# A change to a kernel

A Trainium2 kernel in raw Bass. Each change is traced through the code before it is run; then its result is given, and at the end why.

## The inputs

From the reference program:

~~~python
kernel_name = 'mk_flamingo_gated_d1_seqx_r4_42acc5'
~~~

The reference program's inputs, by name, type and shape:

~~~text
x: float32 [4, 512, 512]
ctx_1024: float32 [4, 512, 256]
g_xattn: float32 [1]
g_ffn: float32 [1]
L0_xattn_in_proj_w: float32 [512, 256]
L0_xattn_conv_w: float32 [512, 1, 4]
L0_xattn_conv_b: float32 [512]
L0_xattn_x_proj_w: float32 [48, 512]
L0_xattn_dt_proj_w: float32 [512, 16]
L0_xattn_dt_proj_b: float32 [512]
L0_xattn_A_log: float32 [512, 16]
L0_xattn_D: float32 [512]
L0_ffn_w_gate: float32 [2048, 512]
L0_ffn_w_up: float32 [2048, 512]
L0_ffn_w_down: float32 [512, 2048]
~~~

## The kernel

This version passes the check below.

~~~python
from contextlib import ExitStack
import concourse.bass as bass
from concourse import mybir
F32 = mybir.dt.float32
BF16 = mybir.dt.bfloat16
FP8 = mybir.dt.float8e4
ALU = mybir.AluOpType
ACT = mybir.ActivationFunctionType
AX = mybir.AxisListType.X
P = 128
BATCH, L, D = 4, 512, 512
DC = 256
NS = 16
RANK = 16
TAPS = 4
F = 2048
NT = D // P
UNITS = BATCH * NT
KC = DC // P
NPROJ = RANK + 2 * NS
GW = 256
FC = F // GW
FK = F // P
WCH = 2048
NW = D * F // P // WCH
LN_EPS, RMS_EPS, Q_EPS = 1e-5, 1e-6, 1e-5
MAGIC = 1.5 * 2.0 ** 23
CH = 2
NCH = NS // CH
NDB = 4
NPR = 4
DK = 3
VE, RR, NMR, M2, REC, XS, CS, CC, SS, MSQ, RH, F1, M3, REC2, FAC, OSC, MH = range(17)
LEAD = 32
class Chain:
    def __init__(self, eng, sem, base, lead=0, apart=None):
        self.eng, self.sem, self.at, self.apart = eng, sem, base + lead, apart
    def do(self, ins):
        ins.then_inc(self.sem, 1)
        self.at = self.at + 1
    def settle(self):
        self.eng.wait_ge(self.sem, self.at)
        if self.apart is not None and not isinstance(self.at, int):
            self.apart(self.eng)
    def step(self, ins):
        self.do(ins)
        self.settle()
def build(nc, x, ctxT, g_x, g_f, w_in, w_conv, b_conv, w_xp, w_dt, b_dt, a_log, d_skip, w_gate, w_up, w_down,
          b_rows, out):
    with ExitStack() as stack:
        def sb(name, shape, dt=F32):
            return stack.enter_context(nc.sbuf_tensor(name, shape, dt))
        def ps(name, shape, dt=F32):
            return stack.enter_context(nc.psum_tensor(name, shape, dt))
        def sem(name):
            return stack.enter_context(nc.semaphore(name))
        dt_all = sb("dt_all", [P, UNITS, L])
        x1 = dt_all[:, :, :].rearrange("p s (t c) -> p s t c", t=NT)
        u2_all = sb("u2_all", [P, UNITS, L])
        wq_gu = sb("wq_gu", [P, NT, FC, 2, GW], FP8)
        wq_dn = sb("wq_dn", [P, FK, D], FP8)
        ident = sb("ident", [P, P])
        ident_b = sb("ident_b", [P, P], BF16)
        ones = sb("ones", [P, P])
        neg_half = sb("neg_half", [P, UNITS])
        a_raw = sb("a_raw", [P, NT, NS])
        a_neg = sb("a_neg", [P, UNITS, NS])
        d_raw = sb("d_raw", [P, NT])
        d_half = sb("d_half", [P, UNITS])
        gates = sb("gates", [P, 2])
        tgate = sb("tgate", [P, 2])
        w_sum = sb("w_sum", [P, 3 * NW])
        w_mean = sb("w_mean", [P, 3])
        w_inv = sb("w_inv", [P, 3])
        k_gate = sb("k_gate", [P, 1])
        k_prod = sb("k_prod", [P, 1])
        k_out = sb("k_out", [P, 1])
        z_mv = sb("z_mv", [P, UNITS, 2])
        z_rstd = sb("z_rstd", [P, UNITS])
        z_nmr = sb("z_nmr", [P, UNITS])
        xdT = sb("xdT", [P, BATCH, NT, NPROJ])
        c_cur = sb("c_cur", [P, NT, NS])
        zn = sb("zn", [P, L])
        zt = sb("zt", [P, L])
        szT = sb("szT", [P, NT * P])
        st_x = sb("st_x", [P, UNITS, 6])
        w_xp_sb = sb("w_xp_sb", [P, NT, NPROJ])
        w_cv = sb("w_cv", [P, NT, TAPS])
        b_cv = sb("b_cv", [P, NT])
        b_bc = sb("b_bc", [P, NS, L])
        area_f = sb("area_f", [P, NW * WCH])
        area_s = sb("area_s", [P, 10752])
        def carve(area, at, cols, dt=F32):
            v = area[:, at:at + cols]
            return v if dt == F32 else v.bitcast(dt)
        h_buf = carve(area_f, 0, F)
        hq = carve(area_f, 2048, F // 2, BF16)
        hqT = carve(area_f, 3072, F // 2, BF16).rearrange("p (k t) -> p k t", t=P)
        t_buf = [carve(area_f, 4096 + GW * i, GW) for i in range(2)]
        xn = carve(area_f, 5120, D)
        xq = carve(area_f, 5632, D // 2, BF16)
        xqT = carve(area_f, 5888, D // 2, BF16).rearrange("p (k t) -> p k t", t=P)
        o_buf = [carve(area_f, 6144 + D * i, D) for i in range(2)]
        st6 = carve(area_f, 7168, 6)
        mv = carve(area_f, 7176, 2)
        sm = carve(area_f, 7184, 32)
        db = [carve(area_s, 1024 * i, 1024).rearrange("p (n l) -> p n l", n=CH) for i in range(NDB)]
        h_st = [carve(area_s, 4096 + L * i, L) for i in range(2)]
        p_st = [carve(area_s, 5120 + L * i, L) for i in range(NPR)]
        du = [carve(area_s, 7168 + L * i, L) for i in range(2)]
        du_skip = carve(area_s, 8192, L)
        xz = [carve(area_s, 8704 + L * i, L) for i in range(2)]
        xr = [carve(area_s, 9728 + L * i, L) for i in range(2)]
        stage = [b_bc[:, :, :].rearrange("p n l -> p (n l)"), area_f[:, :], area_f[:, :]]
        ctx_sb = carve(area_s, 0, 4096).rearrange("p (k b l) -> p k b l", k=KC, b=BATCH)
        xc = [carve(area_s, 4096 + L * i, L) for i in range(NT)]
        xb = [carve(area_s, 8704 + L * i, L) for i in range(NT)]
        th = [zn[:, :], zt[:, :], szT[:, :], carve(area_s, 7680, L)]
        w_in_sb = carve(area_s, 6144, 1024).rearrange("p (k e) -> p k e", k=KC)
        w_dt_sb = carve(area_s, 7168, 512)
        xd = carve(area_s, 7680, 512)
        dtl = carve(area_s, 8192, 512)
        l_buf = [carve(area_s, L * i, L) for i in range(NT)]
        d_buf = [carve(area_s, L * (NT + i), L) for i in range(NT)]
        pA = ps("pA", [P, 2, 512])
        pC = ps("pC", [P, 2, 512])
        pY = ps("pY", [P, 512])
        pG = [ps("pG0", [P, 512]), ps("pG1", [P, 512])]
        pT = ps("pT", [P, 512])
        pTb = pT[:, :].bitcast(BF16)
        px = [pA[:, 0, :], pA[:, 1, :], pC[:, 0, :], pC[:, 1, :]]
        pv = [pG[0][:, :], pG[1][:, :], pA[:, 0, :], pA[:, 1, :]]
        names = """tick c_small c_ctx c_x c_w c_bst c_g0 c_g1 c_g2
                   k_const k_acc k_tap k_conv k_th k_u k_px k_xdp k_xd k_tr k_xdT k_v k_av k_e k_ln k_d1 k_mx k_c k_dt
                   k_st k_zs k_a
                   k_abs k_ws k_wm k_p1 k_p2 k_p3
                   d_xz0 d_xz1 d_xr0 d_xr1 d_bbc0 d_bbc1 d_bbc2 d_bbc3 d_out0 d_out1
                   s_ccur s_exp s_dbu s_scan s_mul s_cb s_ytr s_du s_skip s_zn s_zt s_sz s_szp s_szT s_y s_x1
                   f_bn f_rr f_nm f_xn f_xs f_xm f_xq f_xqp f_xqT f_gu f_t f_a f_h f_sq f_mh f_rh f_hs f_hm f_hq
                   f_hqp f_hqT f_dn f_o""".split()
        S = {n: sem(n) for n in names}
        prime_by = {
            "sp": "c_bst d_out0 d_out1",
            "pe": "s_cb s_ytr s_szp k_tr",
            "gp": "s_dbu s_x1 s_sz k_conv",
            "act": "s_zn s_szT f_hqT k_xd k_xdT",
            "dve": "k_tap k_u k_mx k_dt s_scan s_mul s_y f_h f_o f_xq f_hq f_nm f_hs",
        }
        primed = " ".join(prime_by.values()).split()
        block = stack.enter_context(nc.Block())
        def alone(eng):
            eng.sem_inc(S["tick"], 1)
        def w(eng, name, value):
            if isinstance(value, int) and value <= 0:
                return
            eng.wait_ge(S[name], value + (LEAD if name in primed else 0))
            if not isinstance(value, int) and eng is nc.gpsimd:
                alone(eng)
        def prime(eng, text):
            for name in text.split():
                eng.sem_inc(S[name], LEAD)
        def chain(eng, name, base):
            return Chain(eng, S[name], base, LEAD if name in primed else 0)
        def inc(ins, name):
            ins.then_inc(S[name], 1)
        def phase1_done(eng):
            w(eng, "k_dt", UNITS)
            w(eng, "k_p3", NW)
        def ternary(m, c):
            return wq_gu[:, c, :, m, :] if m < 2 else wq_dn[:, NT * c:NT * c + NT, :]
        def as_ternary(m, v):
            return v.rearrange("p (c f) -> p c f", f=GW if m < 2 else D)
        def raw(m, c):
            return stage[m][:, c * WCH:(c + 1) * WCH] if isinstance(c, int) else stage[m][:, bass.ds(c * WCH, WCH)]
        abs_out = wq_dn[:, 0:2 * NT, :].rearrange("p k d -> p (k d)").bitcast(BF16)
        W_STEPS = {
            0: {0: [("sum", 1)], 1: [("mean", 1)], **{4 + 2 * c: [("p1", (1, c))] for c in range(NW)}},
            1: {2 * c: [("p3", (1, c))] for c in range(NW)},
            2: {**{1 + 2 * c: [("abs", (2, c))] for c in range(NW)}, 10: [("sum", 2)], 12: [("mean", 2)]},
            3: {**{2 * c: [("p1", (2, c))] for c in range(NW)}, **{8 + 2 * c: [("p3", (2, c))] for c in range(NW)}},
        }
        for s, c in [(0, c) for c in range(NW)]:
            W_STEPS[0].setdefault(6 + 2 * c, []).append(("p2", (1, c)))
            W_STEPS[3].setdefault(3 + 2 * c, []).append(("p2", (2, c)))
        def merged(s, slots, tables):
            steps = {}
            for t in tables:
                for n, fs in t.items():
                    steps.setdefault(n, []).extend(fs)
            if isinstance(s, int):
                for n, fs in W_STEPS.get(s, {}).items():
                    for name, arg in fs:
                        if name in slots:
                            steps.setdefault(n, []).append(lambda f=slots[name], a=arg: f(a))
            return steps
        @block.sync
        def _(sp):
            prime(sp, prime_by["sp"])
            for b in range(BATCH):
                sp.dma_start(ctx_sb[:, :, b, :], ctxT[b].rearrange("(k p) l -> p k l", p=P)).then_inc(S["c_ctx"], 16)
                if b == 0:
                    sp.dma_start(w_in_sb, w_in.rearrange("(k p) e -> p k e", p=P)).then_inc(S["c_small"], 16)
                    sp.dma_start(w_cv[:, :, :], w_conv).then_inc(S["c_small"], 16)
                    sp.dma_start(b_cv[:, :], b_conv).then_inc(S["c_small"], 16)
            sp.dma_start(stage[0].rearrange("p (k f) -> p k f", k=NT), w_gate.rearrange("(k p) f -> p k f", p=P)).then_inc(S["c_g0"], 16)
            one = lambda v: v.rearrange("(a n) -> a n", a=1)
            for dst, src in ((w_xp_sb[:, :, :], w_xp.rearrange("(t p) n -> p t n", p=P)), (w_dt_sb[0:RANK, :], w_dt),
                             (w_dt_sb[RANK:RANK + 1, :], one(b_dt)), (a_raw[:, :, :], a_log), (d_raw[:, :], d_skip),
                             (gates[:, 0:1], one(g_x).partition_broadcast(P)), (gates[:, 1:2], one(g_f).partition_broadcast(P))):
                sp.dma_start(dst, src).then_inc(S["c_w"], 16)
            sp.dma_start(dt_all[:, :, :], x.rearrange("b (t p) f -> p (b t) f", p=P)).then_inc(S["c_x"], 16)
            sp.dma_start(stage[1].rearrange("p (k f) -> p k f", k=NT), w_up.rearrange("(k p) f -> p k f", p=P)).then_inc(S["c_g1"], 16)
            with sp.Fori(0, BATCH) as b:
                w(sp, "k_xd", 2 * b + 2)
                sp.dma_start(b_rows[bass.ds(b, 1), :, :].rearrange("a n l -> (a n) l"), xd[RANK:RANK + NS, :]).then_inc(S["c_bst"], 16)
            phase1_done(sp)
            w(sp, "c_bst", 16 * BATCH)
            def at(t, b):
                return t[b] if isinstance(b, int) else t[bass.ds(b, 1)].rearrange("a l d -> (a l) d")
            def load_unit(r, k):
                s = NT * r + k
                w(sp, "s_zn", s - 1)
                w(sp, "s_x1", s - 1)
                xb, t, j = at(x, r), k % NT, k % 2
                sp.dma_start(xz[j], xb[t * P:(t + 1) * P, :]).then_inc(S[f"d_xz{j}"], 16)
                sp.dma_start(xr[j].rearrange("p (t c) -> p t c", t=NT),
                             xb[:, t * P:(t + 1) * P].rearrange("(t p) c -> p t c", p=P)).then_inc(S[f"d_xr{j}"], 16)
            def load_b(r):
                for q in range(4):
                    if not (isinstance(r, int) and r == 0):
                        w(sp, "s_dbu", (r * NT - 1) * NCH + 2 * q + 2)
                    sp.dma_start(b_bc[:, 4 * q:4 * q + 4, :], at(b_rows, r)[4 * q:4 * q + 4, :].partition_broadcast(P)).then_inc(S[f"d_bbc{q}"], 16)
            def store(r, k):
                t = NT * r + k
                if isinstance(t, int) and t < 0:
                    return
                while k < 0:
                    r, k = r - 1, k + NT
                w(sp, "f_o", t + 1)
                sp.dma_start(at(out, r)[k * P:(k + 1) * P, :], o_buf[k % 2]).then_inc(S[f"d_out{k % 2}"], 16)
            def span(r):
                for k in range(-1, NT - 1):
                    load_unit(r, k + 1)
                    if k == -1:
                        load_b(r)
                    store(r, k - 5)
            load_b(0)
            load_unit(0, 0)
            load_unit(0, 1)
            load_unit(0, 2)
            w(sp, "k_p3", 2 * NW)
            sp.dma_start(stage[2].rearrange("p (k d) -> p k d", k=FK), w_down.rearrange("(k p) d -> p k d", p=P)).then_inc(S["c_g2"], 16)
            load_unit(0, 3)
            span(1)
            with sp.Fori(2, BATCH) as r:
                span(r)
            for k in range(-2, NT):
                store(BATCH - 1, k)
            for j in range(2):
                w(sp, f"d_out{j}", 16 * UNITS // 2)
        @block.tensor
        def _(pe):
            prime(pe, prime_by["pe"])
            w(pe, "k_const", 6)
            w(pe, "c_small", 48)
            w(pe, "c_ctx", 16 * BATCH)
            with pe.Fori(0, BATCH) as b:
                for t in range(NT):
                    w(pe, "k_tap", 4 * (2 * b + t // 2) - 4)
                    for k in range(KC):
                        mm = pe.matmul(px[t], w_in_sb[:, k, t * P:(t + 1) * P],
                                       ctx_sb[:, k, bass.ds(b, 1), :].rearrange("p a l -> p (a l)"),
                                       start=(k == 0), stop=(k == KC - 1))
                    inc(mm, "k_px")
            def w_total(m):
                w(pe, "k_abs", NW * m + NW)
                bank = (pC[:, 0, :], pG[1][:, :], pG[0][:, :])[m]
                inc(pe.matmul(bank[:, 0:NW], ones[:, :], w_sum[:, NW * m:NW * m + NW], start=True, stop=True), "k_ws")
            w_total(0)
            w(pe, "c_w", 7 * 16)
            with pe.Fori(0, BATCH) as b:
                w(pe, "k_u", NT * b + NT)
                for k in range(NT):
                    mm = pe.matmul(pY[0:NPROJ, :], w_xp_sb[:, k, :], _row(u2_all, b * NT + k), start=(k == 0), stop=(k == NT - 1))
                inc(mm, "k_xdp")
                w(pe, "k_xd", 2 * b + 2)
                alone(pe)
                for k in range(NT):
                    mm = pe.transpose(pT[:, k * NPROJ:(k + 1) * NPROJ], xd[0:NPROJ, k * P:(k + 1) * P], ident[0:NPROJ, 0:NPROJ])
                inc(mm, "k_tr")
                for t in range(NT):
                    i = b * NT + t
                    w(pe, "k_mx", i - 3)
                    inc(pe.matmul(pv[t], w_dt_sb[0:RANK + 1, t * P:(t + 1) * P], dtl[0:RANK + 1, :],
                                  start=True, stop=True), "k_v")
            phase1_done(pe)
            def c_bcast(s, n):
                if n == 0:
                    w(pe, "s_ccur", s + 1)
                w(pe, "s_mul", s * NS + n - 1)
                for k in range(NT):
                    mm = pe.transpose(pC[:, n % 2, k * P:(k + 1) * P], c_cur[:, k, n:n + 1].to_broadcast([P, P]), ident[:, :])
                inc(mm, "s_cb")
            def y_sum(n, src):
                for k in range(NT):
                    mm = pe.matmul(pY[:, k * P:(k + 1) * P], src[:, k * P:(k + 1) * P], ident[:, :], is_transpose=True,
                                   start=(n == 0 and k == 0), stop=(n == NS and k == NT - 1), skip_group_check=True)
                inc(mm, "s_ytr")
            def z_transpose(s, done):
                w(pe, "s_sz", s + 1)
                w(pe, "f_o", done)
                for i, src in enumerate((zt, zn)):
                    for k in range(NT):
                        mm = pe.matmul(pT[:, k * P:(k + 1) * P], src[:, k * P:(k + 1) * P], ident[:, :], is_transpose=True,
                                       start=(i == 0 and k == 0), stop=(i == 1 and k == NT - 1), skip_group_check=True)
                inc(mm, "s_szp")
            def first_half(t, scans):
                def xq_tr():
                    w(pe, "f_xq", t + 1)
                    w(pe, "s_szT", scans)
                    w(pe, "f_o", t - 1)
                    for k in range(NT):
                        mm = pe.transpose(pTb[:, k * P:(k + 1) * P], xq[:, k * P:(k + 1) * P], ident_b[:, :])
                    inc(mm, "f_xqp")
                def gate_up(c):
                    if c == 0:
                        w(pe, "f_xqT", t + 1)
                    w(pe, "f_h", FC * t + c - 1)
                    alone(pe)
                    for k in range(NT):
                        mm = pe.matmul(pG[c % 2][:, :], xqT[:, k, :], wq_gu[:, k, c, :, :].rearrange("p m f -> p (m f)"),
                                       start=(k == 0), stop=(k == NT - 1))
                    inc(mm, "f_gu")
                steps = {6 + c: [lambda c=c: gate_up(c)] for c in range(FC)}
                steps[5] = [xq_tr]
                return steps
            def second_half(t, tiles):
                def hq_tr(half):
                    if half == 0:
                        w(pe, "f_hq", t + 1)
                        w(pe, "f_xqT", tiles)
                    else:
                        w(pe, "f_hqT", 2 * t + 1)
                    for k in range(FK // 2):
                        kk = half * (FK // 2) + k
                        mm = pe.transpose(pTb[:, k * P:(k + 1) * P], hq[:, kk * P:(kk + 1) * P], ident_b[:, :])
                    inc(mm, "f_hqp")
                def down(part):
                    if part == 0:
                        w(pe, "f_hqT", 2 * t + 2)
                        alone(pe)
                    for k in range(part * DK, min(part * DK + DK, FK)):
                        mm = pe.matmul(pT[:, :], hqT[:, k, :], wq_dn[:, k, :], start=(k == 0), stop=(k == FK - 1))
                    if part * DK + DK >= FK:
                        inc(mm, "f_dn")
                steps = {6: [lambda: hq_tr(0)], 7: [lambda: hq_tr(1)]}
                for part in range(-(-FK // DK)):
                    steps[8 + part] = [lambda part=part: down(part)]
                return steps
            def unit(s, j, t1, t2):
                tables = [{3: [lambda: z_transpose(s, 0 if t2 is None else t2)]}]
                if t1 is not None:
                    tables.append(first_half(t1, s + 1))
                if t2 is not None:
                    tables.append(second_half(t2, t2 + 2))
                steps = merged(s, {"sum": w_total}, tables)
                for n in range(NS + 1):
                    if n < NS:
                        c_bcast(s, n)
                    if n >= 1:
                        if n == 1:
                            w(pe, "s_y", s)
                        w(pe, "s_mul", s * NS + n)
                        y_sum(n - 1, p_st[(n - 1) % NPR])
                    for f in steps.get(n, []):
                        f()
                w(pe, "s_skip", s + 1)
                y_sum(NS, du_skip)
            _units(pe, unit)
            _flush(pe, lambda t: first_half(t, UNITS), lambda t, more: second_half(t, t + 2 if more else UNITS))
        @block.gpsimd
        def _(gp):
            prime(gp, prime_by["gp"])
            inc(gp.memset(ident[:, :], 0.0), "k_const")
            inc(gp.memset(ones[:, :], 1.0), "k_const")
            inc(gp.memset(neg_half[:, :], -0.5), "k_const")
            w(gp, "k_const", 3)
            inc(gp.affine_select(out=ident[:, :], in_=ident[:, :], compare_op=ALU.not_equal, fill=1.0, base=0,
                                 pattern=[[-1, P]], channel_multiplier=1), "k_const")
            w(gp, "k_const", 4)
            inc(gp.tensor_copy(ident_b[:, :], ident[:, :]), "k_const")
            inc(gp.memset(dtl[0:32, :], 1.0), "k_const")
            with gp.Fori(0, BATCH) as b:
                for t in range(NT):
                    w(gp, "k_tap", 4 * (2 * b + t // 2) + 3 + t % 2)
                    w(gp, "k_acc", 2 * (b * NT + t) + 2)
                    inc(gp.tensor_tensor(xc[t][:, 1:L], xc[t][:, 1:L], xb[t][:, 1:L], ALU.add), "k_conv")
            with gp.Fori(0, BATCH) as b:
                for t in range(NT):
                    i = b * NT + t
                    w(gp, "k_d1", i + 1)
                    inc(gp.tensor_tensor(d_buf[t], _row(dt_all, i), d_buf[t], ALU.subtract), "k_c")
            w(gp, "k_st", 2 * UNITS)
            zc = chain(gp, "k_zs", 0)
            zc.step(gp.tensor_scalar(z_rstd[:, :], z_mv[:, :, 1], LN_EPS, None, ALU.add))
            zc.step(gp.tensor_tensor(z_rstd[:, :], z_rstd[:, :], neg_half[:, :], ALU.pow))
            zc.step(gp.tensor_tensor(z_nmr[:, :], z_mv[:, :, 0], z_rstd[:, :], ALU.mult))
            zc.step(gp.tensor_scalar(z_nmr[:, :], z_nmr[:, :], -1.0, None, ALU.mult))
            phase1_done(gp)
            def residual(s, j):
                w(gp, "s_y", s + 1)
                w(gp, f"d_xr{j}", (s // 2) * 16 + 16)
                inc(gp.tensor_tensor(_row(dt_all, s), szT[:, :], xr[j], ALU.add), "s_x1")
            def z_gate(s):
                w(gp, "s_zt", s + 1)
                inc(gp.tensor_tensor(zt[:, :], zt[:, :], zn[:, :], ALU.mult), "s_sz")
            def x_rstd(t):
                w(gp, "f_bn", 3 * t + 3)
                w(gp, "f_xn", t)
                inc(gp.tensor_tensor(sm[:, RR:RR + 1], sm[:, VE:VE + 1], neg_half[:, 0:1], ALU.pow), "f_rr")
            def h_rstd(t):
                w(gp, "f_mh", 3 * t + 3)
                inc(gp.tensor_tensor(sm[:, RH:RH + 1], sm[:, MSQ:MSQ + 1], neg_half[:, 0:1], ALU.pow), "f_rh")
            def unit(s, j, t1, t2):
                w(gp, "s_dbu", s * NCH - NCH)
                inc(gp.tensor_tensor(du[j], _row(dt_all, s), _row(u2_all, s), ALU.mult), "s_du")
                w(gp, "s_du", s + 1)
                for c in range(NCH):
                    if c % 2 == 0:
                        w(gp, f"d_bbc{c // 2}", (s // NT) * 16 + 16)
                    w(gp, "s_scan", s * NS + CH * (c - NDB) + CH)
                    inc(gp.tensor_tensor(db[c % NDB], du[j].rearrange("p (a l) -> p a l", a=1).to_broadcast([P, CH, L]),
                                         b_bc[:, CH * c:CH * c + CH, :], ALU.mult), "s_dbu")
                    if c == 2 and not (isinstance(s, int) and s == 0):
                        residual(s - 1, 1 - j)
                    if c == 3:
                        if t1 is not None:
                            x_rstd(t1)
                        if t2 is not None:
                            h_rstd(t2)
                        z_gate(s)
            _units(gp, unit)
            residual(UNITS - 1, 1)
            _flush(gp, lambda t: {1: [lambda: x_rstd(t)]}, lambda t, more: {1: [lambda: h_rstd(t)]})
        @block.scalar
        def _(act):
            prime(act, prime_by["act"])
            def w_abs(m, c, chunk, dst):
                inc(act.activation(dst, chunk, ACT.Abs, accum_out=w_sum[:, NW * m + c:NW * m + c + 1] if isinstance(c, int)
                                   else w_sum[:, bass.ds(c + NW * m, 1)], saturate=False), "k_abs")
            def w_scale(m, chunk):
                inc(act.activation(chunk, chunk, ACT.Copy, scale=w_inv[:, m:m + 1], bias=MAGIC), "k_p1")
            w(act, "c_small", 48)
            def conv_starts(b, q):
                for t in (2 * q, 2 * q + 1):
                    i = b * NT + t
                    w(act, "k_px", i + 1)
                    w(act, "k_u", i - 3)
                    inc(act.activation(xc[t], px[t], ACT.Identity, scale=w_cv[:, t, TAPS - 1:TAPS], bias=b_cv[:, t:t + 1]), "k_acc")
                    inc(act.activation(xb[t][:, 1:L], px[t][:, 0:L - 1], ACT.Copy, scale=w_cv[:, t, TAPS - 2:TAPS - 1]), "k_acc")
            def silu_tanhs(b, q):
                for t in (2 * q, 2 * q + 1):
                    w(act, "k_conv", b * NT + t + 1)
                    inc(act.activation(th[t], xc[t], ACT.Tanh, scale=0.5), "k_th")
            def gate_sum(b):
                w(act, "k_abs", b)
                w_abs(0, b, raw(0, b), abs_out)
            _pairs(act, conv_starts, silu_tanhs)
            w(act, "c_g0", 16)
            for b in range(BATCH):
                gate_sum(b)
            w(act, "c_w", 7 * 16)
            inc(act.activation(a_raw[:, :, :], a_raw[:, :, :], ACT.Exp), "k_a")
            inc(act.activation(tgate[:, :], gates[:, :], ACT.Tanh), "k_a")
            w(act, "k_const", 6)
            w(act, "k_wm", 3)
            w(act, "c_g1", 16)
            with act.Fori(0, BATCH) as b:
                w(act, "k_xdp", b + 1)
                w(act, "c_bst", 16 * b)
                inc(act.activation(xd[0:NPROJ, :], pY[0:NPROJ, :], ACT.Copy, scale=0.5), "k_xd")
                inc(act.activation(dtl[0:RANK, :], pY[0:RANK, :], ACT.Copy, scale=0.5), "k_xd")
                w_scale(0, raw(0, b))
                w(act, "k_tr", b + 1)
                inc(act.activation(xdT[:, bass.ds(b, 1), :, :].rearrange("p a t n -> p (a t n)"), pT[:, 0:NT * NPROJ],
                                   ACT.Copy, scale=0.5), "k_xdT")
                w(act, "k_st", NT * b + NT)
                for t in range(NT):
                    i = b * NT + t
                    w(act, "k_v", i + 1)
                    alone(act)
                    inc(act.activation(_row(dt_all, i), pv[t], ACT.Abs), "k_av")
                for t in range(NT):
                    i = b * NT + t
                    w(act, "k_av", i + 1)
                    alone(act)
                    inc(act.activation(_row(dt_all, i), _row(dt_all, i), ACT.Exp, scale=-1.0), "k_e")
                for t in range(NT):
                    i = b * NT + t
                    w(act, "k_e", i + 1)
                    w(act, "k_dt", i - 3)
                    alone(act)
                    inc(act.activation(l_buf[t], _row(dt_all, i), ACT.Ln, bias=1.0), "k_ln")
                w(act, "k_abs", NW + b)
                w_abs(1, b, raw(1, b), abs_out)
            phase1_done(act)
            w(act, "k_xdT", BATCH)
            w(act, "k_a", 3)
            w(act, "k_zs", 4)
            def p1(mc):
                w(act, "k_wm", 3 * mc[0] + 3)
                w(act, "k_ws", mc[0] + 1)
                w_scale(mc[0], raw(*mc))
            def p3(mc):
                w(act, "k_p2", NW * mc[0] + mc[1] + 1)
                inc(act.activation(ternary(*mc), as_ternary(mc[0], raw(*mc)), ACT.Copy, bias=-MAGIC, saturate=False), "k_p3")
            def absolute(mc):
                w(act, "c_g2", 16)
                w(act, "k_abs", NW * mc[0] + mc[1])
                w_abs(mc[0], mc[1], raw(*mc), abs_out)
            def first_half(t):
                def norm():
                    w(act, "f_nm", t + 1)
                    w(act, "f_xq", t)
                    inc(act.activation(xn.rearrange("p (a c) -> p a c", a=NT), _tile(x1, t), ACT.Identity, scale=sm[:, RR:RR + 1],
                                       bias=sm[:, NMR:NMR + 1]), "f_xn")
                def scale_x():
                    w(act, "f_xs", 6 * t + 4)
                    inc(act.activation(xn, xn, ACT.Copy, scale=sm[:, XS:XS + 1], bias=MAGIC), "f_xm")
                def copy_xqT():
                    w(act, "f_xqp", t + 1)
                    inc(act.activation(xqT, pTb[:, 0:D].rearrange("p (k t) -> p k t", t=P), ACT.Copy), "f_xqT")
                def gate_tanh(c):
                    w(act, "f_gu", FC * t + c + 1)
                    w(act, "f_h", FC * t + c - 1)
                    inc(act.activation(t_buf[c % 2], pG[c % 2][:, 0:GW], ACT.Tanh, scale=sm[:, CS:CS + 1]), "f_t")
                steps = {6 + c: [lambda c=c: gate_tanh(c)] for c in range(FC)}
                steps.update({2: [norm], 3: [scale_x], 5: [copy_xqT]})
                return steps
            def second_half(t):
                def squares():
                    w(act, "f_h", FC * t + FC)
                    inc(act.activation(hq, h_buf, ACT.Square, accum_out=sm[:, SS:SS + 1]), "f_sq")
                def scale_h():
                    w(act, "f_hs", 5 * t + 4)
                    inc(act.activation(h_buf, h_buf, ACT.Copy, scale=sm[:, FAC:FAC + 1], bias=MAGIC), "f_hm")
                def copy_hqT(half):
                    w(act, "f_hqp", 2 * t + half + 1)
                    inc(act.activation(hqT[:, half * (FK // 2):(half + 1) * (FK // 2), :],
                                       pTb.rearrange("p (k t) -> p k t", t=P), ACT.Copy), "f_hqT")
                return {0: [squares], 2: [scale_h], 6: [lambda: copy_hqT(0)], 7: [lambda: copy_hqT(1)]}
            def unit(s, j, t1, t2):
                def exponential(n):
                    w(act, "s_scan", s * NS + n - 1)
                    inc(act.activation(pA[:, n % 2, :], _row(dt_all, s), ACT.Exp,
                                       scale=a_neg[:, bass.ds(s, 1), n:n + 1].rearrange("p a n -> p (a n)")), "s_exp")
                def z_norm():
                    w(act, f"d_xz{j}", (s // 2) * 16 + 16)
                    w(act, "s_szp", s)
                    inc(act.activation(zn[:, :], xz[j], ACT.Identity, scale=z_rstd[:, bass.ds(s, 1)],
                                       bias=z_nmr[:, bass.ds(s, 1)]), "s_zn")
                    w(act, "s_zn", s + 1)
                    inc(act.activation(zt[:, :], zn[:, :], ACT.Tanh, scale=0.5), "s_zt")
                def z_copy():
                    w(act, "s_szp", s + 1)
                    w(act, "s_x1", s)
                    inc(act.activation(szT[:, :], pT[:, :], ACT.Copy, scale=tgate[:, 0:1]), "s_szT")
                def skip():
                    w(act, "s_ytr", (NS + 1) * s)
                    inc(act.activation(du_skip, _row(u2_all, s), ACT.Copy, scale=d_half[:, bass.ds(s, 1)]), "s_skip")
                tables = [{0: [z_norm], 4: [z_copy], 14: [skip]}]
                if t1 is not None:
                    tables.append(first_half(t1))
                if t2 is not None:
                    tables.append(second_half(t2))
                steps = merged(s, {"p1": p1, "p3": p3, "abs": absolute}, tables)
                exponential(0)
                w(act, "s_cb", s * NS)
                inc(act.activation(c_cur[:, :, :], xdT[:, bass.ds(s // NT, 1), :, RANK + NS:NPROJ].rearrange("p a t n -> p (a t) n"),
                                   ACT.Copy), "s_ccur")
                for n in range(NS):
                    if n + 1 < NS:
                        exponential(n + 1)
                    for f in steps.get(n, []):
                        f()
            _units(act, unit)
            _flush(act, first_half, lambda t, more: second_half(t))
        @block.vector
        def _(dve):
            prime(dve, prime_by["dve"])
            w(dve, "c_small", 48)
            def taps(b, q):
                tc = chain(dve, "k_tap", 4 * (2 * b + q))
                for lag in (2, 3):
                    for t in (2 * q, 2 * q + 1):
                        if lag == 2:
                            w(dve, "k_acc", 2 * (b * NT + t) + 2)
                        else:
                            w(dve, "k_tap", 4 * (2 * b + q) + 1 + t % 2)
                        v = xb[t][:, lag:L]
                        tc.do(dve.scalar_tensor_tensor(out=v, in0=px[t][:, 0:L - lag], scalar=w_cv[:, t, TAPS - 1 - lag:TAPS - lag],
                                                       in1=v, op0=ALU.mult, op1=ALU.add))
            def silus(b, q):
                for t in (2 * q, 2 * q + 1):
                    i = b * NT + t
                    w(dve, "k_th", i + 1)
                    inc(dve.scalar_tensor_tensor(out=_row(u2_all, i), in0=th[t], scalar=1.0, in1=xc[t],
                                                 op0=ALU.add, op1=ALU.mult), "k_u")
            _pairs(dve, taps, silus)
            def w_means(m):
                mc = chain(dve, "k_wm", 3 * m)
                w(dve, "k_ws", m + 1)
                bank = (pC[:, 0, :], pG[1][:, :], pG[0][:, :])[m]
                mc.step(dve.tensor_reduce(w_mean[:, m:m + 1], bank[:, 0:NW], AX, ALU.add))
                mc.step(dve.tensor_scalar(w_mean[:, m:m + 1], w_mean[:, m:m + 1], 1.0 / (F * D), Q_EPS, ALU.mult, ALU.max))
                mc.step(dve.reciprocal(w_inv[:, m:m + 1], w_mean[:, m:m + 1]))
                if m == 1:
                    inc(dve.tensor_scalar(k_gate[:, :], w_mean[:, 0:1], 0.5 / 127.0, None, ALU.mult), "k_a")
                    inc(dve.tensor_scalar(k_prod[:, :], w_mean[:, 0:1], 0.5 / 127.0 ** 2, w_mean[:, 1:2], ALU.mult, ALU.mult), "k_a")
                if m == 2:
                    inc(dve.tensor_scalar(k_out[:, :], w_mean[:, 2:3], 1.0 / 127.0, tgate[:, 1:2], ALU.mult, ALU.mult), "k_a")
            def w_clip(chunk):
                inc(dve.tensor_scalar(chunk, chunk, MAGIC - 1.0, MAGIC + 1.0, ALU.max, ALU.min), "k_p2")
            w_means(0)
            w(dve, "k_a", 2)
            for b in range(BATCH):
                dve.tensor_scalar(a_neg[:, b * NT:(b + 1) * NT, :], a_raw[:, :, :], -1.0, None, ALU.mult)
                dve.tensor_scalar(d_half[:, b * NT:(b + 1) * NT], d_raw[:, :], 0.5, None, ALU.mult)
            inc(dve.tensor_scalar(tgate[:, 0:1], tgate[:, 0:1], 0.5, None, ALU.mult), "k_a")
            w(dve, "c_x", 16)
            with dve.Fori(0, BATCH) as b:
                for t in range(NT):
                    inc(dve.bn_stats(st_x[:, bass.ds(b * NT + t, 1), :].rearrange("p a v -> p (a v)"), _row(dt_all, b * NT + t)), "k_st")
                for t in range(NT):
                    i = b * NT + t
                    w(dve, "k_e", i + 1)
                    w(dve, "k_dt", i - 3)
                    inc(dve.tensor_scalar(d_buf[t], _row(dt_all, i), 1.0, -1.0, ALU.add, ALU.add), "k_d1")
                for t in range(NT):
                    i = b * NT + t
                    w(dve, "k_ln", i + 1)
                    inc(dve.scalar_tensor_tensor(out=l_buf[t], in0=pv[t], scalar=0.0, in1=l_buf[t],
                                                 op0=ALU.max, op1=ALU.add), "k_mx")
                for t in range(NT):
                    i = b * NT + t
                    w(dve, "k_mx", i + 1)
                    w(dve, "k_c", i + 1)
                    inc(dve.tensor_tensor(_row(dt_all, i), l_buf[t], d_buf[t], ALU.add), "k_dt")
                w(dve, "k_p1", b + 1)
                w_clip(raw(0, b))
            w(dve, "k_st", UNITS)
            for i in range(UNITS):
                inc(dve.bn_aggr(z_mv[:, i, :], st_x[:, i, :]), "k_st")
            w(dve, "k_p2", NW)
            dve.tensor_scalar(wq_gu[:, :, :, 0, :].rearrange("p k c f -> p (k c) f"), as_ternary(0, stage[0]), -MAGIC, None,
                              ALU.add, saturate=False).then_inc(S["k_p3"], NW)
            phase1_done(dve)
            w(dve, "k_a", 3)
            def p2(mc):
                w(dve, "k_p1", NW * mc[0] + mc[1] + 1)
                w_clip(raw(*mc))
            col = lambda i: sm[:, i:i + 1]
            def first_half(t):
                def stats():
                    bc = chain(dve, "f_bn", 3 * t)
                    w(dve, "s_x1", (t // NT) * NT + NT)
                    w(dve, "f_rr", t)
                    bc.step(dve.bn_stats(st6, _tile(x1, t)))
                    alone(dve)
                    bc.step(dve.bn_aggr(mv, st6))
                    bc.do(dve.tensor_scalar(col(VE), mv[:, 1:2], 1.0 + RMS_EPS, RMS_EPS * LN_EPS, ALU.mult, ALU.add))
                def nmr():
                    w(dve, "f_rr", t + 1)
                    inc(dve.tensor_scalar(col(NMR), mv[:, 0:1], -1.0, col(RR), ALU.mult, ALU.mult), "f_nm")
                def scales():
                    w(dve, "f_xn", t + 1)
                    xc_ = chain(dve, "f_xs", 6 * t)
                    xc_.step(dve.tensor_reduce(col(M2), xn, AX, ALU.max, apply_absolute_value=True))
                    xc_.step(dve.tensor_scalar(col(M2), col(M2), Q_EPS, None, ALU.max))
                    xc_.step(dve.reciprocal(col(REC), col(M2)))
                    xc_.step(dve.tensor_scalar(col(XS), col(REC), 127.0, None, ALU.mult))
                    xc_.step(dve.tensor_scalar(col(CS), col(M2), k_gate[:, :], None, ALU.mult))
                    xc_.step(dve.tensor_scalar(col(CC), col(M2), k_prod[:, :], col(M2), ALU.mult, ALU.mult))
                def x_round():
                    w(dve, "f_xm", t + 1)
                    inc(dve.tensor_scalar(xq, xn, -MAGIC, None, ALU.add), "f_xq")
                def products(c):
                    w(dve, "f_t", FC * t + c + 1)
                    tb, bank = t_buf[c % 2], pG[c % 2]
                    inc(dve.scalar_tensor_tensor(out=tb, in0=tb, scalar=1.0, in1=bank[:, 0:GW], op0=ALU.add, op1=ALU.mult), "f_a")
                    w(dve, "f_a", FC * t + c + 1)
                    inc(dve.tensor_tensor(h_buf[:, c * GW:(c + 1) * GW], tb, bank[:, GW:2 * GW], ALU.mult), "f_h")
                steps = {7 + c: [lambda c=c: products(c)] for c in range(FC)}
                steps.update({1: [stats], 2: [nmr], 3: [scales], 4: [x_round]})
                return steps
            def second_half(t, j):
                def h_max():
                    hc = chain(dve, "f_mh", 3 * t)
                    w(dve, "f_h", FC * t + FC)
                    hc.step(dve.tensor_reduce(col(MH), h_buf, AX, ALU.max, apply_absolute_value=True))
                def mean_sq():
                    hc = chain(dve, "f_mh", 3 * t + 1)
                    w(dve, "f_sq", t + 1)
                    hc.step(dve.tensor_scalar(col(MSQ), col(SS), col(CC), col(CC), ALU.mult, ALU.mult))
                    hc.do(dve.tensor_scalar(col(MSQ), col(MSQ), 1.0 / F, RMS_EPS, ALU.mult, ALU.add))
                def scales():
                    w(dve, "f_rh", t + 1)
                    hc = chain(dve, "f_hs", 5 * t)
                    hc.step(dve.tensor_scalar(col(F1), col(CC), col(RH), None, ALU.mult))
                    hc.step(dve.tensor_scalar(col(M3), col(MH), col(F1), Q_EPS, ALU.mult, ALU.max))
                    hc.step(dve.reciprocal(col(REC2), col(M3)))
                    hc.step(dve.tensor_scalar(col(FAC), col(REC2), 127.0, col(F1), ALU.mult, ALU.mult))
                    hc.step(dve.tensor_scalar(col(OSC), col(M3), k_out[:, :], None, ALU.mult))
                def h_round():
                    w(dve, "f_hm", t + 1)
                    inc(dve.tensor_scalar(hq, h_buf, -MAGIC, None, ALU.add), "f_hq")
                def output():
                    w(dve, "f_dn", t + 1)
                    w(dve, f"d_out{j}", (t // 2) * 16)
                    inc(dve.scalar_tensor_tensor(out=o_buf[j].rearrange("p (a c) -> p a c", a=NT),
                                                 in0=pT[:, :].rearrange("p (a c) -> p a c", a=NT), scalar=col(OSC),
                                                 in1=_tile(x1, t), op0=ALU.mult, op1=ALU.add), "f_o")
                return {0: [h_max], 1: [mean_sq], 2: [scales], 4: [h_round], 15: [output]}
            def unit(s, j, t1, t2):
                tables = []
                if t1 is not None:
                    tables.append(first_half(t1))
                if t2 is not None:
                    tables.append(second_half(t2, 1 - j))
                steps = merged(s, {"mean": w_means, "p2": p2}, tables)
                for n in range(NS + 1):
                    if n < NS:
                        w(dve, "s_exp", s * NS + n + 1)
                        w(dve, "s_dbu", s * NCH + n // CH + 1)
                        w(dve, "s_mul", s * NS + n - 1)
                        inc(dve.tensor_tensor_scan(h_st[n % 2], pA[:, n % 2, :], db[(n // CH) % NDB][:, n % CH, :], 0.0,
                                                   ALU.mult, ALU.add), "s_scan")
                    if n >= 1:
                        m = n - 1
                        w(dve, "s_scan", s * NS + m + 1)
                        w(dve, "s_cb", s * NS + m + 1)
                        w(dve, "s_ytr", (NS + 1) * s + m - NPR + (0 if m < NPR else 1))
                        inc(dve.tensor_tensor(p_st[m % NPR], h_st[m % 2], pC[:, m % 2, :], ALU.mult), "s_mul")
                    for f in steps.get(n, []):
                        f()
                w(dve, "s_ytr", (NS + 1) * (s + 1))
                w(dve, "s_szT", s + 1)
                inc(dve.tensor_tensor(szT[:, :], pY[:, :], szT[:, :], ALU.mult), "s_y")
            _units(dve, unit)
            _flush(dve, first_half, lambda t, more: second_half(t, t % 2 if isinstance(t, int) else parity[0]), parity)
def _row(t, s):
    return t[:, bass.ds(s, 1), :].rearrange("p a l -> p (a l)")
def _tile(x1, t):
    return x1[:, bass.ds((t // NT) * NT, NT), bass.ds(t % NT, 1), :].rearrange("p a t c -> p a (t c)")
parity = [0]
def _pairs(eng, early, late):
    def body(b, first):
        early(b, 0)
        if not first:
            late(b - 1, 1)
        early(b, 1)
        late(b, 0)
    body(0, True)
    with eng.Fori(1, BATCH) as b:
        body(b, False)
    late(BATCH - 1, 1)
def _units(eng, unit):
    for s in range(NT + 2):
        unit(s, s % 2, s - NT if s >= NT else None, s - NT - 1 if s > NT else None)
    with eng.Fori(NT // 2 + 1, UNITS // 2) as p:
        for j in range(2):
            s = 2 * p + j
            unit(s, j, s - NT, s - NT - 1)
def _flush(eng, first, second, parity=[0]):
    def run(*tables):
        for n in range(NS + 1):
            for t in tables:
                for f in t.get(n, []):
                    f()
    with eng.Fori(UNITS // 2 - 2, UNITS // 2) as p:
        for j in range(2):
            t = 2 * p + j
            parity[0] = 1 - j
            run(first(t), second(t - 1, True))
    run(second(UNITS - 1, False))
_OUT = (BATCH, L, D)
def kernel(**inputs):
    import numpy as np
    import concourse.bacc as bacc
    from concourse.bass_utils import run_bass_kernel_spmd
    pre = "L0_xattn_"
    a = {n: np.asarray(v) for n, v in inputs.items()}
    by_partition = lambda v: v.reshape((NT, P) + v.shape[1:]).swapaxes(0, 1)
    arrays = {
        "x": a["x"],
        "ctxT": a["ctx_1024"].transpose(0, 2, 1),
        "g_x": a["g_xattn"],
        "g_f": a["g_ffn"],
        "w_in": a[pre + "in_proj_w"].T,
        "w_conv": by_partition(a[pre + "conv_w"][:, 0, :]),
        "b_conv": by_partition(a[pre + "conv_b"]),
        "w_xp": a[pre + "x_proj_w"].T,
        "w_dt": a[pre + "dt_proj_w"].T,
        "b_dt": a[pre + "dt_proj_b"],
        "a_log": by_partition(a[pre + "A_log"]),
        "d_skip": by_partition(a[pre + "D"]),
        "w_gate": a["L0_ffn_w_gate"].T,
        "w_up": a["L0_ffn_w_up"].T,
        "w_down": a["L0_ffn_w_down"].T,
    }
    arrays = {n: np.ascontiguousarray(v) for n, v in arrays.items()}
    nc = bacc.Bacc("TRN2", target_bir_lowering=False, num_devices=1)
    aps = [nc.dram_tensor(n, v.shape, F32, kind="ExternalInput").ap() for n, v in arrays.items()]
    b_rows = nc.dram_tensor("b_rows", (BATCH, NS, L), F32, kind="Internal").ap()
    out = nc.dram_tensor("out", _OUT, F32, kind="ExternalOutput").ap()
    build(nc, *aps, b_rows, out)
    r = run_bass_kernel_spmd(nc, [arrays], core_ids=[0])
    return r.results[0]["out"]
~~~

## The check

Each version is built for the chip and then run in the instruction-level simulator with its race detector on. The run must end, and the outputs must be finite and agree with the reference within bounds. A version can fail by a data race, a semaphore race, a deadlock, NaN or inf, wrong values, a read of memory that it has not written, or a refusal by the build. The simulator fills memory that was never written with NaN and refuses most reads of bytes that still belong to an earlier tile. The race detector takes semaphore waits and drains, with what follows from them, as order. Queue order serves between TensorE's matmuls and transposes, except in the row-tile case below; on another engine it does not order a compute instruction's write after an earlier compute instruction's read, whatever the distance. It also counts as data races, when nothing orders them, two engines on one PSUM bank and 32-partition quadrant, reads included; two matmuls from different row tiles of one tiling mode into one bank and quadrant; and two Pool instructions in which different Q7 cores both read or both write the same 16 partitions, the cores being counted from each operand's start partition. A wait on an engine's compute instruction covers its earlier compute instructions. Most reads of SBUF or PSUM bytes last written under another tensor's name are refused, padding included.

## Change 1, to the kernel above

~~~diff
--- before.py
+++ after.py
@@ -130,7 +130,7 @@
         pTb = pT[:, :].bitcast(BF16)
         px = [pA[:, 0, :], pA[:, 1, :], pC[:, 0, :], pC[:, 1, :]]
         pv = [pG[0][:, :], pG[1][:, :], pA[:, 0, :], pA[:, 1, :]]
-        names = """tick c_small c_ctx c_x c_w c_bst c_g0 c_g1 c_g2
+        names = """tick c_small c_ctx0 c_ctx c_x c_w c_bst c_g0 c_g1 c_g2
                    k_const k_acc k_tap k_conv k_th k_u k_px k_xdp k_xd k_tr k_xdT k_v k_av k_e k_ln k_d1 k_mx k_c k_dt
                    k_st k_zs k_a
                    k_abs k_ws k_wm k_p1 k_p2 k_p3
@@ -165,7 +165,7 @@
             ins.then_inc(S[name], 1)
         def phase1_done(eng):
             w(eng, "k_dt", UNITS)
-            w(eng, "k_p3", NW)
+            w(eng, "c_bst", 16 * BATCH)
         def ternary(m, c):
             return wq_gu[:, c, :, m, :] if m < 2 else wq_dn[:, NT * c:NT * c + NT, :]
         def as_ternary(m, v):
@@ -197,7 +197,7 @@
         def _(sp):
             prime(sp, prime_by["sp"])
             for b in range(BATCH):
-                sp.dma_start(ctx_sb[:, :, b, :], ctxT[b].rearrange("(k p) l -> p k l", p=P)).then_inc(S["c_ctx"], 16)
+                sp.dma_start(ctx_sb[:, :, b, :], ctxT[b].rearrange("(k p) l -> p k l", p=P)).then_inc(S["c_ctx0" if b == 0 else "c_ctx"], 16)
                 if b == 0:
                     sp.dma_start(w_in_sb, w_in.rearrange("(k p) e -> p k e", p=P)).then_inc(S["c_small"], 16)
                     sp.dma_start(w_cv[:, :, :], w_conv).then_inc(S["c_small"], 16)
@@ -210,11 +210,9 @@
                 sp.dma_start(dst, src).then_inc(S["c_w"], 16)
             sp.dma_start(dt_all[:, :, :], x.rearrange("b (t p) f -> p (b t) f", p=P)).then_inc(S["c_x"], 16)
             sp.dma_start(stage[1].rearrange("p (k f) -> p k f", k=NT), w_up.rearrange("(k p) f -> p k f", p=P)).then_inc(S["c_g1"], 16)
-            with sp.Fori(0, BATCH) as b:
+            def store_b(b):
                 w(sp, "k_xd", 2 * b + 2)
-                sp.dma_start(b_rows[bass.ds(b, 1), :, :].rearrange("a n l -> (a n) l"), xd[RANK:RANK + NS, :]).then_inc(S["c_bst"], 16)
-            phase1_done(sp)
-            w(sp, "c_bst", 16 * BATCH)
+                sp.dma_start(at(b_rows, b), xd[RANK:RANK + NS, :]).then_inc(S["c_bst"], 16)
             def at(t, b):
                 return t[b] if isinstance(b, int) else t[bass.ds(b, 1)].rearrange("a l d -> (a l) d")
             def load_unit(r, k):
@@ -244,9 +242,16 @@
                     if k == -1:
                         load_b(r)
                     store(r, k - 5)
+            store_b(0)
+            w(sp, "c_bst", 16)
+            w(sp, "k_p3", NW)
             load_b(0)
+            w(sp, "k_u", UNITS)
             load_unit(0, 0)
             load_unit(0, 1)
+            with sp.Fori(1, BATCH) as b:
+                store_b(b)
+            w(sp, "c_bst", 16 * BATCH)
             load_unit(0, 2)
             w(sp, "k_p3", 2 * NW)
             sp.dma_start(stage[2].rearrange("p (k d) -> p k d", k=FK), w_down.rearrange("(k p) d -> p k d", p=P)).then_inc(S["c_g2"], 16)
@@ -263,15 +268,18 @@
             prime(pe, prime_by["pe"])
             w(pe, "k_const", 6)
             w(pe, "c_small", 48)
-            w(pe, "c_ctx", 16 * BATCH)
-            with pe.Fori(0, BATCH) as b:
+            w(pe, "c_ctx0", 16)
+            def project(b):
                 for t in range(NT):
                     w(pe, "k_tap", 4 * (2 * b + t // 2) - 4)
                     for k in range(KC):
-                        mm = pe.matmul(px[t], w_in_sb[:, k, t * P:(t + 1) * P],
-                                       ctx_sb[:, k, bass.ds(b, 1), :].rearrange("p a l -> p (a l)"),
+                        mm = pe.matmul(px[t], w_in_sb[:, k, t * P:(t + 1) * P], _row(ctx_sb[:, k, :, :], b),
                                        start=(k == 0), stop=(k == KC - 1))
                     inc(mm, "k_px")
+            project(0)
+            w(pe, "c_ctx", 16 * (BATCH - 1))
+            with pe.Fori(1, BATCH) as b:
+                project(b)
             def w_total(m):
                 w(pe, "k_abs", NW * m + NW)
                 bank = (pC[:, 0, :], pG[1][:, :], pG[0][:, :])[m]
@@ -474,13 +482,14 @@
             inc(act.activation(tgate[:, :], gates[:, :], ACT.Tanh), "k_a")
             w(act, "k_const", 6)
             w(act, "k_wm", 3)
+            for c in range(NW):
+                w_scale(0, raw(0, c))
             w(act, "c_g1", 16)
             with act.Fori(0, BATCH) as b:
                 w(act, "k_xdp", b + 1)
                 w(act, "c_bst", 16 * b)
                 inc(act.activation(xd[0:NPROJ, :], pY[0:NPROJ, :], ACT.Copy, scale=0.5), "k_xd")
                 inc(act.activation(dtl[0:RANK, :], pY[0:RANK, :], ACT.Copy, scale=0.5), "k_xd")
-                w_scale(0, raw(0, b))
                 w(act, "k_tr", b + 1)
                 inc(act.activation(xdT[:, bass.ds(b, 1), :, :].rearrange("p a t n -> p (a t n)"), pT[:, 0:NT * NPROJ],
                                    ACT.Copy, scale=0.5), "k_xdT")
@@ -627,6 +636,11 @@
                 dve.tensor_scalar(a_neg[:, b * NT:(b + 1) * NT, :], a_raw[:, :, :], -1.0, None, ALU.mult)
                 dve.tensor_scalar(d_half[:, b * NT:(b + 1) * NT], d_raw[:, :], 0.5, None, ALU.mult)
             inc(dve.tensor_scalar(tgate[:, 0:1], tgate[:, 0:1], 0.5, None, ALU.mult), "k_a")
+            for c in range(NW):
+                w(dve, "k_p1", c + 1)
+                w_clip(raw(0, c))
+                w(dve, "k_p2", c + 1)
+                inc(dve.tensor_scalar(ternary(0, c), as_ternary(0, raw(0, c)), -MAGIC, None, ALU.add, saturate=False), "k_p3")
             w(dve, "c_x", 16)
             with dve.Fori(0, BATCH) as b:
                 for t in range(NT):
@@ -646,14 +660,9 @@
                     w(dve, "k_mx", i + 1)
                     w(dve, "k_c", i + 1)
                     inc(dve.tensor_tensor(_row(dt_all, i), l_buf[t], d_buf[t], ALU.add), "k_dt")
-                w(dve, "k_p1", b + 1)
-                w_clip(raw(0, b))
             w(dve, "k_st", UNITS)
             for i in range(UNITS):
                 inc(dve.bn_aggr(z_mv[:, i, :], st_x[:, i, :]), "k_st")
-            w(dve, "k_p2", NW)
-            dve.tensor_scalar(wq_gu[:, :, :, 0, :].rearrange("p k c f -> p (k c) f"), as_ternary(0, stage[0]), -MAGIC, None,
-                              ALU.add, saturate=False).then_inc(S["k_p3"], NW)
             phase1_done(dve)
             w(dve, "k_a", 3)
             def p2(mc):
~~~

### Trace

1. The hunks, in order.
 - Names: `c_ctx0` is added.
 - `phase1_done`: the `k_p3` wait becomes `c_bst` 16*BATCH = 64.
 - SP ctx loads: b = 0 signals `c_ctx0`, b = 1..3 signal `c_ctx`.
 - SP stores: the loop becomes `store_b`; SP's `phase1_done` (`k_dt`, `k_p3`) is gone.
 - SP order: `store_b(0)`, waits, `load_b(0)`, `k_u` wait, two unit loads, stores 1..3, `c_bst` 64, unit 2.
 - PE: `project(0)` is peeled off, then a loop 1..3; the moving operand is taken with `_row`.
 - ACT: the four `w_scale(0, ...)` move ahead of the batch loop.
 - DVE: clips and rounding of `w_gate` move ahead of the batch loop, chunk by chunk, with `k_p3` +1 each; the old clips and the single +NW are removed.

2. Names and shapes. `store_b` refers to `at`, which is defined below it, but the first call `store_b(0)` comes after both definitions, so the closure resolves. `at(b_rows, 0)` is `[16, 512]`, and `xd[16:32, :]` is `[16, 512]`. `_row(ctx_sb[:, k, :, :], b)` takes a `[p, b, l]` view and gives `[128, 512]`; with b = 0, `bass.ds(0, 1)` serves as it does in `_row(dt_all, s)` for integer s. The names come to 87 semaphores, under the 256 on the core, of which some are reserved.

3. PE projection. `project(0)` waits `c_small` 48 and `c_ctx0` 16, one DMA, so the full 16 means landed. `w(pe, "k_tap", ...)` gets -4, -4, 0, 0 and returns early. Does px need a wait there? Nothing has used pA or pC before, so no. For b = 1, t = 0 the wait is 4 (+32): taps of b 0, q 0 are done, and these waited for `k_acc`, so both readers of px[0] and px[1] are finished. t = 2 waits 8, which covers px[2], px[3]. b = 3, t = 3 waits 24, the taps of b 2. `c_ctx` 48 is the total of its three DMAs, so no partial count can meet it.

4. ACT scaling of `w_gate`. `w_scale(0, raw(0, c))` writes in place what `w_abs(0, c)` read on the same engine, and queue order does not protect that. ACT first waits `k_wm` 3; DVE's means waited `k_ws` 1, and PE waited `k_abs` 4. So all four reads are complete. `w_inv[:, 0:1]` is the third step of that chain, also covered. `k_p1` goes 1..4, then 5..8 for m = 1: unchanged totals.

5. DVE rounding. For c = 0: wait `k_p1` 1, clip, `k_p2` becomes 1, wait 1, round, `k_p3` becomes 1. For c = 3: 4, 4, 4. The read after write on the chunk has its semaphore wait. Shapes: `ternary(0, c)` is `wq_gu[:, c, :, 0, :]`, `[128, 8, 256]`; `as_ternary` gives 2048 as 8 x 256. Chunk c of stage[0] is k = c since WCH = F = 2048, so the layout equals the old whole-tensor write. FP8 output from DVE into SBUF with `saturate=False` has the old form. `abs_out` lies in `wq_dn`, not in `wq_gu`.

6. Counts after the move. m = 1 uses `k_p2` NW + c + 1 = 5..8 and `k_p3` 5..8, still right. Could an ACT `k_p3` increment meet SP's wait for 4 early? ACT's first one follows `k_p2` 5, a DVE instruction later than all four roundings, and ACT's `phase1_done` as well. No.

7. `load_b(0)` writes b_bc, which is stage[0]. Readers and writers there were the `w_gate` DMA, ACT abs and scale, DVE clip and round. SP waits `k_p3` 4 with the last rounding, and DVE waited for ACT through `k_p1`. All are ordered. No later code touches stage[0]; the old in-loop `w_scale` and `w_clip` are removed. Its DRAM source is row 0, stored and waited by `w(sp, "c_bst", 16)`. While it is in flight, `store_b(1..3)` write rows 1..3, disjoint. GpSimd reads b_bc behind `d_bbc` 16.

8. Early unit loads. xz[0], xz[1], xr[0], xr[1] are area_s columns 8704 to 10752, exactly xb[0..3]. Is xb still live? SP waits `k_u` 16. Silu 15 waited `k_th` 16; ACT waited `k_conv` 16 before it; those GpSimd adds are the last readers of xb, after all taps. So xb is dead. dtl ends at 8704 and xd at 8192, so neither is touched, although both stay live. The loads read the input x only, and `s_zn`, `s_x1` at -1 and 0 need no wait.

9. The `c_bst` count. With several DMAs on one semaphore the Trainium skill (DMA: Bandwidth & Descriptors) warns that early increments of a later one can fill the count. Store b+1 waits `k_xd` 2b + 4, and ACT writes xd of b+1 only after `c_bst` 16(b+1). So one store is in flight at a time, and 16, 32, 48, 64 are exact. SP's prime of 32 precedes them.

10. Deadlock? SP at `store_b(0)` needs `k_xd` 2: ACT needs `c_g1` (issued), `k_xdp` 1, `k_wm` 3, none waiting on a later SP item. SP's `k_p3` 4 needs ACT's scales, which come before the batch loop, and DVE before `c_x`. `k_u` 16 is long met. Then `store_b(1)` frees ACT's wait of 32 for b = 2. ACT at b = 1 needs 16, from store 0. All engines' `c_bst` 64 comes before SP's first wait on `s_zn`. No cycle.

11. Loss of `k_p3` and SP's `k_dt`. What needed them? PE's first read of `wq_gu` is in unit 4, behind `s_mul` and `f_xq` from DVE, later than the roundings. ACT's p3 for m = 1 precedes `f_xqT`. The `w_down` load into area_f waits `k_p3` 8: all p3 reads of `w_up`, which waited for DVE clips. SP writes nothing else before phase 2; `load_unit(0, 2)` waits `s_zn` and `s_x1` 1.

12. Phase 2 writes over phase 1 bytes. du[1] (7680 to 8192) covers xd: `c_bst` 64 closes the last store's read directly, and PE's transposes of xd are covered by `k_dt` 16 through `k_mx`, `k_v`. db covers l_buf and d_buf: `k_dt` 16. pY and pT reads by ACT precede `k_ln`, hence `k_dt`. pA, as pv[2] and pv[3], was read by DVE before `k_mx`, covered too.

13. Weighing. No fault was found. The riskiest new access is the early load into xz/xr over xb, closed by `w(sp, "k_u", UNITS)`; next is `load_b(0)` over stage[0], closed by `w(sp, "k_p3", NW)`. The numbers computed are the same. The forecast is a pass; the remaining risk lies in some unseen build rule on waits.

Verdict before the run: it passes the check (chance of passing: 90 in 100).

### Result

The version passed the check.

## Why change 1 passed

A near version failed with a data race:

~~~text
RaceCondition: Single-core race (core 0)
WRITE(area_s) without proper synchronization with prior op READ(area_s) that updates c_bst to 96, but this WRITE only waited on c_bst >= 80. The prior op is SDMA packets on HWDGE queue of SP (qSPDynamicHW) engines 0,1,2,3,4,5,6,7,8,9,10,11,12,13,14,15 (#28 on engine 0).
Prior Instruction I-99 :  SP DMACopy out=[dt.float32@b_rows_set:R[SP_tmp_97][[512, 16], [1, 512]], R64[SP_bcreg1_lo:SP_bcreg1_hi]] in=[dt.float32@area_s_set+179712:[[10752, 16], [1, 512]], R64[SP_bcreg1_lo:SP_bcreg1_hi]] queue=qSPDynamicHW mode=Copy oob_is_err=True cce_op=AluOpType.bypass single_packet=False ant_dge_precooked=True  update:S[c_bst]+=16
[cut]
~~~

From that version to this one:

~~~diff
--- before.py
+++ after.py
@@ -166,5 +166,5 @@
         def phase1_done(eng):
             w(eng, "k_dt", UNITS)
-            w(eng, "k_p3", NW)
+            w(eng, "c_bst", 16 * BATCH)
         def ternary(m, c):
             return wq_gu[:, c, :, m, :] if m < 2 else wq_dn[:, NT * c:NT * c + NT, :]
~~~

The weak place is `xd`. Its last store, `store_b(3)`, reads partitions 16 to 31 of `area_s` from column 7680. The message's offset agrees: 16 * 10752 + 7680 = 179712. In phase 2, `du[1]` covers columns 7680 to 8192, and GpSimd writes it in unit 1.

Before the change, SP waited for `c_bst` 64 before `load_b(0)`, so GpSimd's `d_bbc` waits in unit 0 also ordered that write after the store. Now the only `c_bst` wait before `load_b(0)` is `w(sp, "c_bst", 16)`, and `b_bc` can arrive while later stores are pending. The protection is `w(eng, "c_bst", 16 * BATCH)` in `phase1_done`, which GpSimd passes before its first unit.

The near version had `w(eng, "k_p3", NW)` there. Its message gives a store that raises `c_bst` to 96, which is the prime of 32 plus 64. The write had waited only for 80, which is 32 plus 48: ACT's `w(act, "c_bst", 16 * b)` at b = 3. The writer is cut from the message and is likely `du[1]`. The rule comes from the message, and the Trainium skill's DMA page agrees: only the full completion count means that a DMA is done. The chip result was not run.

The trace in hindsight. The forecast was right. Step 12 decided it: it names `du[1]` over `xd` and closes the last store's read by `c_bst` 64, the line whose absence made the near version fail. Step 9 supplies the exact counts, one store in flight at a time. Step 13 ranked the loads over `xb` and `b_bc` as riskier; the runs shown do not test that ranking. The pass settles for the checker the early loads of steps 7 and 8, the removed waits of step 11 and the doubt about an unseen build rule.

To carry over. When a DMA store's completion wait is moved behind loads that other engines wait on, check every engine that later overwrites the store's SBUF source: its order may have come through those loads, and a wait for the full count, its own or through an engine that has passed one, then supplies it.
